# A change to a kernel

A Trainium2 kernel in raw Bass. Each change is traced through the code before it is run; then its result is given, and at the end why.

## The inputs

From the reference program:

~~~python
kernel_name = 'mk_perceiver_d1_seqx_r4_58ed81'
~~~

The reference program's inputs, by name, type and shape:

~~~text
x: float32 [16, 64, 256]
ctx_1024: float32 [16, 1601, 256]
L0_xattn_Wq: float32 [256, 1024]
L0_xattn_Wk: float32 [256, 1024]
L0_xattn_Wv: float32 [256, 1024]
L0_xattn_Wk_ip: float32 [256, 1024]
L0_xattn_Wv_ip: float32 [256, 1024]
L0_xattn_Wk_ap: float32 [256, 1024]
L0_xattn_Wv_ap: float32 [256, 1024]
L0_xattn_Wo: float32 [1024, 256]
L0_xattn_bo: float32 [256]
L0_xattn_rel_k: float32 [33, 64]
L0_xattn_rel_v: float32 [33, 64]
L0_xattn_alpha: float32 []
L0_xattn_beta: float32 []
L0_attn_w_attn: float32 [256, 768]
L0_attn_b_attn: float32 [768]
L0_attn_w_proj: float32 [256, 256]
L0_attn_b_proj: float32 [256]
L0_ffn_gate_w: float32 [8, 256]
L0_ffn_w1: float32 [8, 256, 256]
L0_ffn_b1: float32 [8, 256]
L0_ffn_w2: float32 [8, 256, 256]
L0_ffn_b2: float32 [8, 256]
L0_ffn_w3: float32 [8, 256, 256]
L0_ffn_b3: float32 [8, 256]
L0_ffn_sw1: float32 [512, 256]
L0_ffn_sw2: float32 [512, 256]
L0_ffn_sw3: float32 [256, 512]
~~~

## The kernel

This version passes the check below. Parts that the changes do not touch are left out, as marked.

~~~python
from contextlib import ExitStack
import math
import numpy as np
import concourse.bass as bass
from concourse import mybir
from concourse.alu_op_type import AluOpType as ALU
F32 = mybir.dt.float32
F16 = mybir.dt.float16
ACT = mybir.ActivationFunctionType
X = mybir.AxisListType.X
P = 128
B, NQ, D = 16, 64, 256
T = B * NQ
TT = T // P
KD = D // P
H, HD = 16, 64
INNER = H * HD
PAIRS = H // 2
TXT, IMG, CTX = 77, 16, 1601
TI = TXT + IMG
EVEN = TI // 16 * 16
AUD = CTX - TI
NCH = -(-AUD // P)
# ... lines 24 to 31 left out
SA, SW, SP = 16.0, 256.0, 4096.0
# ... lines 33 to 38 left out
def split_hi(act, hi, src, scale):
    return act.activation(hi, src, ACT.Copy, scale=scale)
def split_lo(dve, lo, src, hi, scale):
    return dve.scalar_tensor_tensor(out=lo, in0=src, scalar=scale, in1=hi, op0=ALU.mult, op1=ALU.subtract)
def split_hi_in_place(act, hi, src, scale, scaled):
    act.activation(src, src, ACT.Copy, scale=scale).then_inc(scaled[0], 1)
    act.wait_ge(*scaled)
    return act.activation(hi, src, ACT.Copy)
class Mem:
    def __init__(self, nc, ctx, side="left"):
        self.nc, self.ctx, self.side, self.sems = nc, ctx, side, []
    def sb(self, name, shape, dt=F32):
        return self.ctx.enter_context(self.nc.sbuf_tensor(name, shape, dt, side=self.side))
    def ps(self, name, shape, dt=F32):
        return self.ctx.enter_context(self.nc.psum_tensor(name, shape, dt))
    def sem(self, name):
        handle = self.ctx.enter_context(self.nc.semaphore(name))
        self.sems.append(handle)
        return handle
def make_identity(pool, ident, made):
    pool.memset(ident, 0.0).then_inc(made, 1)
    pool.wait_ge(made, 1)
    pool.affine_select(out=ident, in_=ident, compare_op=ALU.not_equal, fill=1.0, base=0,
                       pattern=[[-1, ident.shape[1]]], channel_multiplier=1).then_inc(made, 1)
class Norm:
    def __init__(self, m, name):
        self.stats = m.sb(name + "_stats", [P, TT, 6])
        self.mean_var = m.sb(name + "_mean_var", [P, TT, 2])
        self.rstd = m.sb(name + "_rstd", [P, TT])
        self.power = m.sb(name + "_power", [P, TT])
        self.stats_ready = m.sem(name + "_stats_ready")
        self.moments_ready = m.sem(name + "_moments_ready")
        self.rstd_ready = m.sem(name + "_rstd_ready")
        self.xn_ready = m.sem(name + "_xn_ready")
    def pool(self, pool):
        pool.memset(self.power[:, :], -0.5).then_inc(self.rstd_ready, 1)
        pool.wait_ge(self.moments_ready, TT)
        pool.tensor_scalar(self.rstd[:, :], self.mean_var[:, :, 1], EPS, None, ALU.add).then_inc(self.rstd_ready, 1)
        pool.wait_ge(self.rstd_ready, 2)
        pool.tensor_tensor(self.rstd[:, :], self.rstd[:, :], self.power[:, :], ALU.pow).then_inc(self.rstd_ready, 1)
    def tile_statistics(self, dve, x, t):
        dve.bn_stats(self.stats[:, t, :], x[:, t, :]).then_inc(self.stats_ready, 1)
    def moments(self, dve):
        for t in range(TT):
            dve.wait_ge(self.stats_ready, t + 1)
            dve.bn_aggr(self.mean_var[:, t, :], self.stats[:, t, :]).then_inc(self.moments_ready, 1)
    def normalize(self, dve, xn, x):
        dve.wait_ge(self.rstd_ready, 3)
        for t in range(TT):
            dve.tensor_scalar(xn[:, t, :], x[:, t, :], self.mean_var[:, t, 0:1], self.rstd[:, t:t + 1],
                              ALU.subtract, ALU.mult).then_inc(self.xn_ready, 1)
def weight_rows(w):
    return w.rearrange("(k p) n -> p k n", p=P)
class AudioWeights:
    def __init__(self, m):
        self.wkT = [m.sb(f"wkT_{n}", [P, PAIRS, D], F16) for n in "hl"]
        self.wv = [m.sb(f"wv_{n}", [P, KD, INNER], F16) for n in "hl"]
        self.gains = m.sb("gains", [P, 2])
class AudioContext:
    def __init__(self, m, ctx):
        self.nat = m.sb("ctx_nat", [P, B, D])
        self.loaded = m.sem("nat_loaded")
        self.ctx = ctx.rearrange("b j d -> (b j d)")
    def load(self, sp, at, tail_at):
        sp.dma_start(self.nat[:, 0:NCH - 1, :], self.ctx[bass.ds(at, (NCH - 1) * P * D)].rearrange("(p c d) -> p c d", p=P, d=D)).then_inc(self.loaded, 16)
        sp.dma_start(self.nat[0:TAIL, NCH - 1, :], self.ctx[bass.ds(tail_at, TAIL * D)].rearrange("(p d) -> p d", p=TAIL)).then_inc(self.loaded, 16)
    def load_first(self, sp):
        self.load(sp, TI * D, TI * D + (NCH - 1) * P * D)
class RelativeTables:
    def __init__(self, m):
        self.kT = [m.sb(f"relkT_{n}", [P, NREL], F16) for n in "hl"]
        self.far = m.sb("far", [P, 2, TXT])
class QueryDiagonals:
    def __init__(self, m, q):
        self.tiles = [[m.sb(f"q_diag_{n}{i}", [P, PAIRS, P], F16) for n in "hl"] for i in range(2)]
        self.rows = m.sb("q_rows", [P, 2, 2, PAIRS, NQ], F16)
        self.q = q
        self.zeroed = m.sem("q_diag_zeroed")
        self.loaded = m.sem("q_rows_loaded")
        self.ready = m.sem("q_diag_ready")
    def zero(self, pool):
        for parity in range(2):
            for s in range(2):
                pool.memset(self.tiles[parity][s][:, :, :], 0.0).then_inc(self.zeroed, 1)
    def load(self, sp, b):
        for s in range(2):
            sp.dma_start(self.rows[:, b % 2, s, :, :].rearrange("p m q -> p (m q)"), self.q[s, b]).then_inc(self.loaded, 16)
    def block(self, b, s, e):
        h = slice(e * HD, (e + 1) * HD)
        return self.tiles[b % 2][s][h, :, h], self.rows[h, b % 2, s, :, :]
class Front:
    def __init__(self, m):
        C, F = NCH * D, KD * PAIRS * P
        whole = m.sb("front", [P, 2 * B * PAIRS * NQ], F16)
        self.qT = [whole[:, s * B * PAIRS * NQ:(s + 1) * B * PAIRS * NQ].rearrange("p (b m q) -> p b m q", b=B, m=PAIRS) for s in range(2)]
# ... lines 134 to 139 stand in the diff
        self.csplit_hi, self.csplit_lo = m.sem("csplit_hi"), m.sem("csplit_lo")
def by_k(bank):
    return bank[:, 0:KD * P].rearrange("p (k q) -> p k q", k=KD)
def ctx_chunks(j):
    if 2 * j + 2 < NCH:
        return [(slice(0, P), slice(2 * j, 2 * j + 2))]
    return [(slice(0, P), slice(2 * j, 2 * j + 1)), (slice(0, TAIL), slice(2 * j + 1, 2 * j + 2))]
def project(nc, m, a, scr, x, ident, audio, rel, queries, context, front):
    qT = front.qT
    xn = m.sb("xn_a", [P, TT, D])
    xnT = [m.sb(f"xnT_a{s}", [P, KD, T], F16) for s in "hl"]
    ctx_ti = context.nat[0:TI, :, :]
    txtT = [m.sb(f"txtT_{s}", [P, KD, B, TXT], F16) for s in "hl"]
    imgT = [m.sb(f"imgT_{s}", [P, KD, B, IMG], F16) for s in "hl"]
    staged = [m.sb(f"staged{i}", [P, KD, INNER]) for i in range(2)]
    names = ["Wq", "Wk", "Wk_ip", "Wv", "Wv_ip"]
    W = {n: [m.sb(f"{n}_{s}", [P, KD, INNER], F16) for s in "hl"] for n in names[2:]}
    W["Wq"] = [w[:, :, :].rearrange("p m d -> p (m d)").rearrange("p (k n) -> p k n", k=KD) for w in audio.wkT]
    W["Wk"] = audio.wv
    loads = names + ["Wk_ap", "Wv_ap"]
    VB = 4
    KT = m.sb("KT", [P, B, 2, PAIRS, TI], F16)
# ... lines 162 to 168 left out
    norm = Norm(m, "norm_a")
# ... lines 170 to 189 left out
    NPREP = NCH // 2
    REL_BANK, FOLD_BANKS = 3, (1, 2, 3)
    XN, CT, Q, K = 0, TT // 2, TT // 2 + B // 2, TT // 2 + B // 2 + 2 * PAIRS
    G = 4
    NK = B // G + 1
# ... lines 195 to 197 left out
    block = m.ctx.enter_context(nc.Block())
    @block.sync
    def _(sp):
        sp.dma_start(x[:, :, :], a["x"].rearrange("(t b) q d -> (b q) t d", b=2)).then_inc(x_loaded, 16)
        for n, name in enumerate(loads):
            if n >= 2:
                sp.wait_ge(w_lo, n - 1)
            sp.dma_start(staged[n % 2][:, :, :], weight_rows(a[name])).then_inc(w_loaded[name], 16)
            if n == 0:
                for rows in (slice(0, EVEN), slice(EVEN, TI)):
                    sp.dma_start(ctx_ti[rows, :, :], a["ctx"][:, rows, :].rearrange("b j d -> j b d")).then_inc(ctx_loaded, 16)
            if n == 1:
# ... lines 210 to 212 left out
                for c, ab in enumerate(("alpha", "beta")):
                    sp.dma_start(audio.gains[:, c:c + 1], a[ab].rearrange("(a b) -> a b", a=1).broadcast_to([P, 1])).then_inc(ab_loaded, 16)
                sp.wait_ge(zeros_made, 1)
                for slot in range(4):
                    sp.dma_start(scr["skew_p"][slot], zeros[:, :]).then_inc(pads_stored, 16)
# ... lines 218 to 227 left out
        HALF = PAIRS // 2
        for half in range(2):
            sp.wait_ge(job_hi, K + (half + 1) * HALF * NK)
            sp.wait_ge(job_lo, K + (half + 1) * HALF * NK)
            for s in range(2):
                dst = scr["kt"].rearrange("b p (s m j) -> p b s m j", s=2, m=PAIRS)[:, :, s, half * HALF:(half + 1) * HALF, :]
                sp.dma_start(dst, KT[:, :, s, half * HALF:(half + 1) * HALF, :]).then_inc(kt_stored, 16)
        row = 0
        for c, (_, _, _, n) in enumerate(v_chunks):
# ... lines 237 to 255 left out
    def _(pool):
# ... lines 257 to 289 left out
        src = bank[:, (CT + g) % 8, 0:4 * TI].rearrange("p (k b j) -> p k b j", k=KD, b=2)
        return src[:, :, :, 0:TXT], src[:, :, :, TXT:TI]
    @block.tensor
    def _(pe):
# ... lines 294 to 338 left out
        for c, (name, src, at, rows) in enumerate(v_chunks):
# ... lines 340 to 368 left out
    def _(act):
        def hi(job, dst, src, scale):
# ... lines 371 to 392 left out
        for i in range(0, PAIRS):
            for n in range(NK):
                src, dst = (bank[:, (n + 4) % 8, 0:G * TXT], KT[:, n * G:(n + 1) * G, 0, :, 0:TXT]) if n < NK - 1 else \
# ... lines 396 to 400 left out
        for c, (_, _, _, rows) in enumerate(v_chunks):
# ... lines 402 to 415 left out
            elif g in range(PAIRS // 2):
                act.wait_ge(wk_turned, g + 1)
                src, dst = wk_job(g)
                split_hi(act, dst[0], src, SW).then_inc(wk_hi, 1)
            elif g == PAIRS // 2:
                act.wait_ge(w_loaded["Wv_ap"], 16)
                split_hi_in_place(act, audio.wv[0][:, :, :], staged[0][:, :, :], SW, (w_scaled, 6)).then_inc(w_hi, 1)
                act.wait_ge(v_loaded, 16)
                split_hi(act, v_heads[:, 0, :].rearrange("r (h d) -> r h d", h=H), v_rows[:, :].unsqueeze(1).broadcast_to([NREL, H, HD]), SA).then_inc(relv_hi, 1)
        act.wait_ge(ab_loaded, 32)
        act.activation(audio.gains[:, :], audio.gains[:, :], ACT.Tanh).then_inc(tanh_ready, 1)
        for p in range(PAIRS):
            act.wait_ge(front.fold_ready, p + 1)
            split_hi(act, front.qf[0][:, :, p, :], by_k(bank[:, FOLD_BANKS[p % 3], :]), SA / (SA * SW)).then_inc(front.fold_hi, 1)
    @block.vector
    def _(dve):
        def lo(job, dst, src, hi_, scale):
            dve.wait_ge(job_hi, job)
            split_lo(dve, dst, src, hi_, scale).then_inc(job_lo, 1)
# ... lines 435 to 440 left out
        dve.tensor_tensor(W[names[0]][1][:, :, :], staged[0][:, :, :], W[names[0]][0][:, :, :], ALU.subtract).then_inc(w_lo, 1)
# ... lines 442 to 450 left out
        for i in range(0, PAIRS // 4):
            for u in range(4):
                for n in range(2):
                    job = Q + 2 * u + n
                    dst = [q[:, n * (B // 2):(n + 1) * (B // 2), i * 4 + u, :] for q in qT]
                    lo(i * 8 + (job + 1), dst[1], bank[:, job % 8, :].rearrange("p (b q) -> p b q", q=NQ), dst[0], SCALE * SA / (SA * SW))
        for i in range(0, PAIRS):
            for n in range(NK):
                if n < NK - 1:
                    src, dst = bank[:, (n + 4) % 8, 0:G * TXT], [KT[:, n * G:(n + 1) * G, s, :, 0:TXT] for s in range(2)]
                else:
                    src, dst = bank[:, (n + 4) % 8, 0:B * IMG], [KT[:, :, s, :, TXT:TI] for s in range(2)]
                dst = [d[:, :, bass.ds(i, 1), :].squeeze(2) for d in dst]
# ... lines 464 to 466 left out
        for c, (_, _, _, rows) in enumerate(v_chunks):
            if c >= VB:
                dve.wait_ge(v_stored[c % VB], 16 * (c // VB))
            for n in range(2):
                job = V + 2 * c + n
                io = [v_out[c % VB][0:rows, s, n * 512:(n + 1) * 512] for s in range(2)]
                lo(job + 1, io[1], bank[0:rows, (4 + (job - V) % 5) % 8, :], io[0], SA / (SA * SW))
            g = c - NPREP
            if c < NPREP:
                dve.wait_ge(front.csplit_hi, c + 1)
                for ps, cs in ctx_chunks(c):
                    ins = split_lo(dve, front.ctx_s[1][ps, cs, :], context.nat[ps, cs, :], front.ctx_s[0][ps, cs, :], SA)
                ins.then_inc(front.csplit_lo, 1)
            elif g in range(PAIRS // 2):
                dve.wait_ge(wk_hi, g + 1)
                src, dst = wk_job(g)
                split_lo(dve, dst[1], src, dst[0], SW).then_inc(wk_lo, 1)
            if g == 0:
                dve.wait_ge(queries.zeroed, 4)
                dve.wait_ge(queries.loaded, 64)
            if g in (0, 1, 2, 3):
                for e in range(2):
                    dst, src = queries.block(g // 2, g % 2, e)
                    dve.tensor_copy(dst, src).then_inc(queries.ready, 1)
            if g == PAIRS // 2:
                dve.wait_ge(relv_hi, 1)
                split_lo(dve, v_heads[:, 1, :].rearrange("r (h d) -> r h d", h=H), v_rows[:, :].unsqueeze(1).broadcast_to([NREL, H, HD]),
                         v_heads[:, 0, :].rearrange("r (h d) -> r h d", h=H), SA).then_inc(relv_lo, 1)
        for p in range(PAIRS):
            dve.wait_ge(front.fold_hi, p + 1)
            split_lo(dve, front.qf[1][:, :, p, :], by_k(bank[:, FOLD_BANKS[p % 3], :]), front.qf[0][:, :, p, :], SA / (SA * SW)).then_inc(front.fold_lo, 1)
        dve.wait_ge(tanh_ready, 1)
# ... lines 499 to 505 stand in the diff
    ctx_s = [front.ctx_s, [m.sb(f"ctx_{s}1", [P, NCH, D], F16) for s in "hl"]]
    ctxT = [front.ctxT, [m.sb(f"ctxT_{s}1", [P, NCH, KD, P], F16) for s in "hl"]]
    qf = front.qf
    prob = m.sb("prob", [P, AUD])
    prob_s = [[m.sb(f"prob_{s}{i}", [P, NCH * P], F16) for s in "hl"] for i in range(2)]
    PT = [[m.sb(f"probT_{s}{i}", [P, NCH, P], F16) for s in "hl"] for i in range(2)]
    BD = queries.tiles
    u_sb = m.sb("u_sb", [P, D])
    UT = [m.sb(f"uT_{s}", [P, KD, P], F16) for s in "hl"]
# ... lines 515 to 527 left out
    PTt = [m.sb(f"tprobT_{s}", [KV, 2, 512], F16) for s in "hl"]
# ... lines 529 to 546 left out
    u_ready, rden_ready, u_normed = m.sem("u_ready"), m.sem("rden_ready"), m.sem("u_normed")
# ... lines 548 to 552 left out
    csplit_hi, csplit_lo = front.csplit_hi, front.csplit_lo
# ... lines 554 to 560 left out
    block = m.ctx.enter_context(nc.Block())
# ... lines 562 to 564 left out
    LAST = B * PAIRS
# ... lines 566 to 583 left out
    def _(sp):
# ... lines 585 to 597 left out
        def store_scores(b, half):
            sp.wait_ge(ext_ready, 2 * (2 * b + half + 1))
            sp.dma_start(scr["skew_r"][b, half], ext[half][:, :, :].rearrange("q x m -> q (x m)")).then_inc(ext_stored, 16)
# ... lines 601 to 619 left out
        def turn_high(r):
            if r == 0:
                sp.wait_ge(pad_zeroed, 4)
            if r >= 2:
                sp.wait_ge(u_ready, r - 1)
# ... lines 625 to 629 left out
        def turn_ctx(b, j):
            if b == 1 and j == 0:
                sp.wait_ge(ctx_pad_zeroed, 4)
            sp.wait_ge(csplit_lo, b * NPREP + j + 1)
            for s in range(2):
                sp.dma_start_transpose(ctxT[b % 2][s][:, 2 * j:2 * j + 2, :, :].rearrange("d c k j -> d (c k) j"),
                                       ctx_s[b % 2][s][:, 2 * j:2 * j + 2, :].rearrange("j c d -> j (c d)")).then_inc(ctxt_loaded[j // 2], 16)
        sp.dma_start(Vb[TI:KV, :, :].rearrange("j s n -> j (s n)"), scr["relv"]).then_inc(relv_loaded, 16)
# ... lines 638 to 643 left out
        def body(b, parity, left):
# ... lines 645 to 649 left out
            prepared = (b + 2) * NPREP
            for p in range(PAIRS):
# ... lines 652 to 656 left out
                if r + 2 < LAST:
# ... lines 658 to 662 left out
                if r + 2 < LAST:
                    turn_low(r + 2)
                for j in pieces_at(r)[2]:
                    turn_ctx(b + 1, j)
                if p == 1 and b:
                    sp.wait_ge(td_ready, 2 * b)
                    load_v(vt_at, vi_at)
                if p == 2 and left:
                    sp.wait_ge(ta_ready, 2 * b + 2)
                    load_kt(kt_at)
                if p == 2 and left > 1:
# ... lines 674 to 679 stand in the diff
        batches(sp, body)
    @block.gpsimd
    def _(pool):
        for s in range(2):
            pool.memset(ctx_s[1][s][96:P, NCH - 1, :], 0.0).then_inc(ctx_pad_zeroed, 1)
        pool.wait_ge(ctx_pad_zeroed, 4)
        for i in range(2):
            for s in range(2):
                pool.memset(prob_s[i][s][:, AUD:NCH * P], 0.0).then_inc(pad_zeroed, 1)
        pool.memset(OT[:, :, :], 0.0).then_inc(ot_added, 1)
        def prob_lo(r):
            if r >= 2:
                pool.wait_ge(pt_loaded[r % 2], 32 * (r // 2))
            hi, lo = prob_s[r % 2]
            for n, c in enumerate(HALVES):
                pool.wait_ge(psplit_hi, 2 * r + n + 1)
                pool.tensor_tensor(lo[:, c], prob[:, c], hi[:, c], ALU.subtract).then_inc(psplit_lo, 1)
        def extend(b, half):
            n = 2 * b + half + 1
            t = ext[half]
            pool.wait_ge(ext_mid, n)
            pool.tensor_copy(t[:, 0:REL0, :], t[:, REL0:REL0 + 1, :].broadcast_to([P, REL0, 4])).then_inc(ext_ready, 1)
            pool.tensor_copy(t[:, REL1:EXT, :], t[:, REL1 - 1:REL1, :].broadcast_to([P, EXT - REL1, 4])).then_inc(ext_ready, 1)
        def shift(b, half):
# ... lines 704 to 706 left out
            pool.tensor_tensor(text, text, tmax[:, 0, :].unsqueeze(1).broadcast_to([P, TXT, 4]), ALU.subtract).then_inc(ts_ready, 1)
            pool.tensor_tensor(image, image, tmax[:, 1, :].unsqueeze(1).broadcast_to([P, IMG, 4]), ALU.subtract).then_inc(ts_ready, 1)
        def add_relative(b, half):
# ... lines 710 to 712 left out
            pool.tensor_tensor(text, text, Rq[half][:, :, :], ALU.add).then_inc(r_added, 1)
        def scale(b, half):
# ... lines 715 to 718 left out
            pool.tensor_tensor(text, text, tsum[:, 0, :].unsqueeze(1).broadcast_to([P, TXT, 4]), ALU.mult).then_inc(tp_ready, 1)
            pool.tensor_tensor(image, image, tsum[:, 1, :].unsqueeze(1).broadcast_to([P, IMG, 4]), ALU.mult).then_inc(tp_ready, 1)
# ... lines 721 to 723 left out
            pool.tensor_tensor(far_prob[:, :, :, :], text.unsqueeze(1).broadcast_to([P, 2, TXT, 4]),
                               rel.far[:, :, :].unsqueeze(3).broadcast_to([P, 2, TXT, 4]), ALU.mult).then_inc(far_ready, 1)
# ... lines 726 to 742 left out
    def _(pe):
# ... lines 744 to 837 left out
        def body(b, parity, left):
            for p in range(PAIRS):
                r = b * 8 + p
                if p == 0:
                    pe.wait_ge(csplit_lo, (b + 1) * NPREP)
                prob_ctx(r, parity, 0)
                if left:
                    if p == 0:
                        pe.wait_ge(queries.ready, (b + 2) * 4)
# ... lines 847 to 866 left out
    def _(act):
# ... lines 868 to 879 left out
        def u_hi(r):
            act.wait_ge(ut_ready, r + 1)
            split_hi(act, UT[0][:, :, :], M0_k, SA).then_inc(ut_hi, 1)
# ... lines 883 to 886 left out
        def fold_hi_(count, p, bank=M0):
            act.wait_ge(fold_ready, count)
            split_hi(act, qf[0][:, :, p, :], by_k(bank), SA / (SA * SW)).then_inc(fold_hi, 1)
# ... lines 890 to 893 left out
        def body(b, parity, left):
            for p in range(PAIRS):
                r = b * 8 + p
                if r + 2 < LAST:
                    prob_exp(r + 2)
                if left:
                    fold_hi_((b + 1) * 8 + (p + 1), p)
                if r + 2 < LAST:
# ... lines 902 to 908 left out
                if p in TURN_AT:
                    half = TURN_AT.index(p)
                    act.wait_ge(tc_ready, 2 * b + half + 1)
                    split_hi(act, PTt[0][:, half, :], M1[0:KV, :], SP).then_inc(ptt_hi, 1)
                u_hi(r)
                turned, target, pieces = pieces_at(r + 1)
                for j in pieces:
                    if j == 0:
# ... lines 917 to 922 stand in the diff
                    act.wait_ge(queries.loaded, (b + 3) * 32)
                    for e in range(2):
                        dst, src = queries.block(b + 2, half, e)
                        act.activation(dst, src, ACT.Copy).then_inc(queries.ready, 1)
                if p in MAX_AT:
                    half = MAX_AT.index(p)
                    act.wait_ge(ts_ready, 2 * (2 * b + half + 1))
                    act.activation(tprob[half][:, 0:TI, :], tprob[half][:, 0:TI, :], ACT.Exp).then_inc(te_ready, 1)
        batches(act, body)
    @block.vector
    def _(dve):
        def row_max(r, n):
            dve.wait_ge(scores_ready, r * 3 + (n + 1))
            dve.tensor_reduce(maxes[:, n:n + 1], S[:, n, 0:width(n)], X, ALU.max).then_inc(maxes_ready, 1)
            if n == SB - 1:
# ... lines 938 to 940 left out
                dve.tensor_scalar(negmax[:, :], top[:, :], -1 / (SA * SA), math.log(SP), ALU.mult, ALU.add).then_inc(negmax_ready, 1)
        def u_lo(r):
            dve.wait_ge(ut_hi, r + 1)
            split_lo(dve, UT[1][:, :, :], M0_k, UT[0][:, :, :], SA).then_inc(ut_lo, 1)
        def u_norm(r, p):
# ... lines 946 to 948 left out
            dve.wait_ge(u_ready, r + 1)
            dve.tensor_scalar(u_sb[:, :], Ub[:, 0:D], rden[:, 0:1], gains[:, 1:2], ALU.mult, ALU.mult).then_inc(u_normed, 1)
        def add_heads(b, pairs, src, scale):
            for e in range(2):
                h = slice(e * HD, (e + 1) * HD)
                dst = OT[h, pairs, bass.ds(b * NQ, NQ)]
                ins = dve.scalar_tensor_tensor(out=dst, in0=src[h, :, h], scalar=scale, in1=dst, op0=ALU.mult, op1=ALU.add)
            return ins
        def add_audio(b, r, p):
# ... lines 958 to 960 left out
            add_heads(b, slice(p, p + 1), M0[:, 0:P].unsqueeze(1), 1 / (SA * SW)).then_inc(ot_added, 1)
        def fold_lo_(count, p, bank=M0):
            dve.wait_ge(fold_hi, count)
            split_lo(dve, qf[1][:, :, p, :], by_k(bank), qf[0][:, :, p, :], SA / (SA * SW)).then_inc(fold_lo, 1)
        def ctx_lo(count, j, parity):
            hi, lo = ctx_s[parity]
# ... lines 967 to 969 left out
            ins.then_inc(csplit_lo, 1)
# ... lines 971 to 974 left out
        def text_sums(b, half):
# ... lines 976 to 978 left out
            dve.tensor_reduce(tsum[:, 1, :], tprob[half][:, TXT:TI, :].rearrange("p x m -> p m x"), X, ALU.add).then_inc(tsum_ready, 1)
# ... lines 980 to 983 left out
        def text_ends(b, half):
            dve.wait_ge(far_ready, 2 * b + half + 1)
            ends = tprob[half][:, TI:KV:NREL - 1, :]
            dve.tensor_reduce(ends, far_prob[:, :, :, :].rearrange("p c x m -> p c m x"), X, ALU.add).then_inc(ends_ready, 1)
        def text_add(b, half, r):
            dve.wait_ge(td_ready, 2 * b + half + 1)
            dve.wait_ge(ot_added, r + 1)
            add_heads(b, slice(4 * half, 4 * half + 4), M2[:, :].rearrange("p (q c) -> p q c", q=4), 1 / (SP * SA)).then_inc(text_added, 1)
        def text(b, r, p):
            if p in TURN_AT:
                half = TURN_AT.index(p)
                dve.wait_ge(ptt_hi, 2 * b + half + 1)
                split_lo(dve, PTt[1][:, half, :], M1[0:KV, :], PTt[0][:, half, :], SP).then_inc(ptt_lo, 1)
# ... lines 997 to 1001 left out
            for n in range(SB):
                row_max(r, n)
        for n in range(SB):
            row_max(2, n)
        def body(b, parity, left):
            for p in range(PAIRS):
                r = b * 8 + p
# ... lines 1009 to 1014 stand in the diff
                    text_max(b, MAX_AT.index(p))
                if p - 1 in SUMS_AT:
                    text_ends(b, SUMS_AT.index(p - 1))
                if left:
                    fold_lo_((b + 1) * 8 + (p + 1), p)
                u_norm(r, p)
                text(b, r, p)
                follows = r + 3 < LAST
                if follows:
                    row_max(r + 3, 0)
                u_lo(r)
                if follows:
                    row_max(r + 3, 1)
                add_audio(b, r, p)
# ... lines 1029 to 1097 stand in the diff
            dve.scalar_tensor_tensor(out=x[:, t, :], in0=bank[:, t, 0:D], scalar=1 / (SA * SW), in1=x[:, t, :],
                                     op0=ALU.mult, op1=ALU.add).then_inc(x_ready, 1)
            dve.wait_ge(x_ready, t + 1)
            norm.tile_statistics(dve, x, t)
# ... lines 1102 to 1110 stand in the diff
            mm.then_inc(y_ready, 1)
class TurnedTokens:
    def __init__(self, m, name, bank):
        self.T = [m.sb(f"{name}_T{s}", [P, KD, T], F16) for s in "hl"]
        self.bank = bank
        self.ready, self.hi, self.lo = m.sem(name + "_turned"), m.sem(name + "_T_hi"), m.sem(name + "_T_lo")
    def tensor(self, pe, xn, xn_ready, ident):
        for g in range(TT // 2):
            pe.wait_ge(xn_ready, 2 * g + 2)
            for k in range(KD):
                for t in range(2):
                    at = (2 * k + t) * P
                    mm = pe.transpose(self.bank[:, g, at:at + P], xn[:, 2 * g + t, k * P:(k + 1) * P], ident[:, :])
            mm.then_inc(self.ready, 1)
    def io(self, g, s):
        return self.T[s][:, :, g * 2 * P:(g + 1) * 2 * P], self.bank[:, g, :].rearrange("p (k t) -> p k t", k=KD)
    def scalar(self, act):
        for g in range(TT // 2):
            act.wait_ge(self.ready, g + 1)
            split_hi(act, *self.io(g, 0), SA).then_inc(self.hi, 1)
    def vector(self, dve):
        for g in range(TT // 2):
            dve.wait_ge(self.hi, g + 1)
            dst, src = self.io(g, 1)
            split_lo(dve, dst, src, self.io(g, 0)[0], SA).then_inc(self.lo, 1)
def self_attention(nc, m, a, x, weights, norm, next_norm, ident, used):
    SH, SHD, G = 16, D // 16, 8
# ... lines 1138 to 1141 left out
    wp = [m.sb(f"w_proj_{s}", [P, KD, D], F16) for s in "hl"]
# ... lines 1143 to 1156 left out
    oT = [m.sb(f"self_oT_{s}", [P, KD, T], F16) for s in "hl"]
    swapped = [m.sb(f"xn_b_swapped_{s}", [P, KD, T], F16) for s in "hl"]
# ... lines 1159 to 1175 left out
    xb_ready, y_ready, y_added = m.sem("xb2_ready"), m.sem("self_y_ready"), m.sem("x2_ready")
    block = m.ctx.enter_context(nc.Block())
# ... lines 1178 to 1180 left out
    def _(sp):
        sp.dma_start(b_rows[:, :], a["b_attn"][0:2 * D].rearrange("(m p) -> m p", p=P)).then_inc(b_loaded, 16)
        sp.dma_start(b_v[:, :], a["b_attn"][2 * D:3 * D].rearrange("(o n) -> o n", o=1).broadcast_to([P, D])).then_inc(bv_loaded, 16)
        sp.dma_start(b_p[:, :], a["b_proj"].rearrange("(o n) -> o n", o=1).broadcast_to([P, D])).then_inc(bp_loaded, 16)
        sp.dma_start(wp_f[:, :, :], weight_rows(a["w_proj"])).then_inc(wp_loaded, 16)
        for sem in used:
            sp.sem_clear(sem)
    @block.gpsimd
    def _(pool):
        pool.memset(spread[:, :], 1.0).then_inc(mask_ready, 1)
        pool.wait_ge(mask_ready, 1)
        pool.affine_select(out=spread[:, :], in_=spread[:, :], compare_op=ALU.is_ge, fill=0.0, base=0,
                           pattern=[[-SHD, G]], channel_multiplier=1).then_inc(mask_ready, 1)
        pool.wait_ge(mask_ready, 2)
        pool.affine_select(out=spread[:, :], in_=spread[:, :], compare_op=ALU.is_ge, fill=0.0, base=SHD - 1,
                           pattern=[[SHD, G]], channel_multiplier=-1).then_inc(mask_ready, 1)
        pool.memset(vd[:, :, :, :, :], 0.0).then_inc(vd_cleared, 1)
        pool.wait_ge(mask_ready, 3)
        pool.wait_ge(qk_out, NQK)
        for u in range(TT * NG):
            t, g = divmod(u, NG)
            if u >= AHEAD:
                pool.wait_ge(s_ready, u - (AHEAD - 1))
            for e in range(2):
                k = qk[:, NG + g, (2 * t + e) * NQ:(2 * t + e + 1) * NQ]
                pool.tensor_tensor(kd[(2 * u + e) % (2 * AHEAD)][:, :, :], k.unsqueeze(1).broadcast_to([P, G, NQ]),
                                   spread[:, :].unsqueeze(2).broadcast_to([P, G, NQ]), ALU.mult).then_inc(kd_ready, 1)
            if u == 0:
                pool.wait_ge(norm.xn_ready, TT)
                pool.wait_ge(bp_loaded, 16)
                pool.tensor_tensor(x[:, :, :], x[:, :, :], b_p[:, :].unsqueeze(1).broadcast_to([P, TT, D]), ALU.add).then_inc(xb_ready, 1)
        next_norm.pool(pool)
    @block.tensor
    def _(pe):
        turned.tensor(pe, xn, norm.xn_ready, ident)
# ... lines 1216 to 1222 stand in the diff
                pe.wait_ge(qk_out, job - 2)
            if job == 0:
                pe.wait_ge(bias_ready, 1)
            for k in range(KD):
                mm = mm3(pe, bank[:, 4 + job % 3, :], [x_[:, k, c * P:(c + 1) * P] for x_ in w],
                         [x_[:, k, n * 512:(n + 1) * 512] for x_ in turned.T], k == 0, k == KD - 1)
            mm.then_inc(qk_ready, 1)
        for job in range(2 * TT):
# ... lines 1231 to 1235 left out
            for k in range(KD):
                lhs = [x_[:, k, t * P:(t + 1) * P] for x_ in (swapped if other else turned.T)]
                mm = mm3(pe, bank[:, job % 2, 0:D], lhs, [x_[:, k, 2 * D:3 * D] for x_ in w], k == 0, k == KD - 1)
            mm.then_inc(v_ready, 1)
        def scores(u):
# ... lines 1241 to 1244 left out
            for e in range(2):
                h = slice(e * NQ, (e + 1) * NQ)
# ... lines 1247 to 1297 left out
    def _(act):
# ... lines 1299 to 1329 left out
    def _(dve):
# ... lines 1331 to 1333 left out
        for src, dst in zip(turned.T, swapped):
            src, dst = [v[:, :, :].rearrange("p k (t e q) -> p (k t) e q", e=2, q=NQ) for v in (src, dst)]
# ... lines 1336 to 1391 left out
def experts(nc, m, a, x, norm, out, ident):
    E, HID, SHID = 8, 256, 512
    KH, KS = HID // P, SHID // P
    HALF = T // 2
# ... lines 1396 to 1398 left out
    gate = [m.sb(f"gate_{s}", [P, KD, E], F16) for s in "hl"]
# ... lines 1400 to 1403 left out
    before = m.sb("before", [P, E, E])
# ... lines 1405 to 1410 left out
    wT = [m.sb(f"gate_T{s}", [E, T], F16) for s in "hl"]
# ... lines 1412 to 1415 left out
    we = [[m.sb(f"expert_{s}{i}", [P, 3, KD, HID], F16) for s in "hl"] for i in range(2)]
    sf = m.sb("shared_f", [P, 3, 1024])
    ws = [m.sb(f"shared_w_{s}", [P, 3, 1024], F16) for s in "hl"]
    ta = [m.sb(f"ta{i}", [P, KH, HALF]) for i in range(2)]
    tb = [m.sb(f"tb{i}", [P, KH, HALF]) for i in range(2)]
    hT = [[m.sb(f"hT_{s}{i}", [P, KH, HALF], F16) for s in "hl"] for i in range(2)]
    acc = m.sb("acc", [P, KD, T])
    sg = m.sb("shared_prod", [P, KS, HALF])
    sh = [m.sb(f"shared_prod_{s}", [P, KS, HALF], F16) for s in "hl"]
# ... lines 1425 to 1445 left out
    block = m.ctx.enter_context(nc.Block())
# ... lines 1447 to 1459 left out
    def _(sp):
        sp.dma_start(sf[:, 0, :].rearrange("p (j d) -> p j d", j=KS), a["sw1"].rearrange("(j p) d -> p j d", p=P)).then_inc(shared_loaded, 16)
        sp.dma_start(sf[:, 1, :].rearrange("p (j d) -> p j d", j=KS), a["sw2"].rearrange("(j p) d -> p j d", p=P)).then_inc(shared_loaded, 16)
        sp.dma_start(sf[:, 2, :].rearrange("p (k i) -> p k i", k=KD), a["sw3"].rearrange("(k p) i -> p k i", p=P)).then_inc(shared_loaded, 16)
        sp.dma_start(gate_rows[:, :], a["gate_w"]).then_inc(gate_loaded, 16)
        for n, b in enumerate(("b1", "b2", "b3")):
            sp.dma_start(bias_rows[n * E * KH:(n + 1) * E * KH, :], a[b].rearrange("e (k p) -> (e k) p", p=P)).then_inc(bias_loaded, 16)
        def load_expert(at, parity):
            for n, w in enumerate(names):
                flat = a[w].rearrange("e h d -> (e h d)")[bass.ds(at, HID * D)]
                sp.dma_start(wf[parity][:, n, :, :], flat.rearrange("(k p d) -> p k d", k=KH, p=P)).then_inc(wf_loaded[parity], 16)
        load_expert(0, 0)
        load_expert(HID * D, 1)
        for i in range(0, E // 2 - 1):
            for parity in range(2):
                at = i * (2 * HID * D) + (parity + 2) * HID * D
                sp.wait_ge(we_lo, i * 6 + (3 * parity + 3))
                load_expert(at, parity)
        for t in range(TT):
            sp.wait_ge(fin_added, t + 1)
            sp.dma_start(out.rearrange("(t b) q d -> (b q) t d", b=2)[:, t, :], xn[:, t, :]).then_inc(stored, 16)
        sp.wait_ge(stored, 16 * TT)
    @block.gpsimd
    def _(pool):
        pool.memset(select[:, :, :], 0.0).then_inc(consts, 1)
        pool.wait_ge(consts, 1)
        pool.affine_select(out=select[:, :, :], in_=select[:, :, :], compare_op=ALU.not_equal, fill=1.0, base=0,
                           pattern=[[-1, E], [0, P]], channel_multiplier=1).then_inc(consts, 1)
        pool.wait_ge(consts, 2)
        pool.memset(before[:, :, :], 1.0).then_inc(consts, 1)
        pool.wait_ge(consts, 3)
        pool.affine_select(out=before[:, :, :], in_=before[:, :, :], compare_op=ALU.is_gt, fill=0.0, base=0,
                           pattern=[[1, E], [-1, E]], channel_multiplier=0).then_inc(consts, 1)
        pool.wait_ge(consts, 4)
        pool.wait_ge(gstep, 6)
        pool.tensor_tensor(equal[:, :, :, :].rearrange("p t e j -> p t (e j)"), equal[:, :, :, :].rearrange("p t e j -> p t (e j)"),
                          before[:, :, :].rearrange("p e j -> p (e j)").unsqueeze(1).broadcast_to([P, TT, E * E]), ALU.mult).then_inc(rank_step, 1)
        pool.wait_ge(rank_step, 1)
        pool.tensor_tensor(above[:, :, :, :].rearrange("p t e j -> p (t e j)"), above[:, :, :, :].rearrange("p t e j -> p (t e j)"),
                          equal[:, :, :, :].rearrange("p t e j -> p (t e j)"), ALU.add).then_inc(rank_step, 1)
        pool.wait_ge(sz_out, 2 * KD)
        def body(u, e, half, parity, very_last, last):
            at = acc[:, :, half * HALF:(half + 1) * HALF]
            pool.wait_ge(yt_ready, u + 2)
            pool.tensor_tensor(at, at, tb[half][:, :, :], ALU.add).then_inc(acc_ready, 1)
        units(pool, body)
# ... lines 1506 to 1513 left out
    def _(pe):
# ... lines 1515 to 1564 left out
        for n, (src, at) in enumerate(((gs, 6), (mask, 4))):
# ... lines 1566 to 1633 left out
    def _(act):
# ... lines 1635 to 1692 left out
    def _(dve):
# ... lines 1694 to 1697 left out
        for job in range(6):
            dve.wait_ge(ws_hi, job + 1)
            dst = shared_turn(job)[1]
# ... lines 1701 to 1735 left out
        split_lo(dve, wT[1][:, :], bank[0:E, 6:8, :].rearrange("p a b -> p (a b)"), wT[0][:, :], SP).then_inc(gT_lo, 1)
        for job in range(NT2):
            e, n = divmod(job, 2)
            dve.wait_ge(mb_ready, job + 1)
            dve.tensor_scalar(MB[:, e, n * HALF:(n + 1) * HALF], bank[:, M_BANK[job % 3], :], 1 / (SA * SW), None, ALU.mult).then_inc(mb_out, 1)
        def weights_lo(e, parity, which):
            for n in which:
                dve.wait_ge(we_hi, e * 3 + (n + 1))
                split_lo(dve, we[parity][1][:, n, :, :], bank[:, 4 + (3 * parity + n) % 2, :].rearrange("p (k c) -> p k c", k=KD),
                         we[parity][0][:, n, :, :], SW).then_inc(we_lo, 1)
# ... lines 1746 to 1751 left out
        def weigh(u, e, half, first):
# ... lines 1753 to 1766 left out
            split_lo(dve, hT[half][1][:, :, :], ta[half][:, :, :], hT[half][0][:, :, :], SA).then_inc(h_lo, 1)
# ... lines 1768 to 1771 left out
        def body(u, e, half, parity, very_last, last):
            if not (last and parity == 1):
                weights_lo(e + 1, 1 - parity, (0, 1) if half == 0 else (2,))
            if not very_last:
                ne, nhalf, _ = next_of(e, half, parity)
# ... lines 1777 to 1784 left out
        for t in range(TT):
            dve.wait_ge(fin_ready, t + 1)
            dve.tensor_tensor(xn[:, t, :], bank[:, t, 0:D], x[:, t, :], ALU.add).then_inc(fin_added, 1)
INPUTS = {"x": "x", "ctx": "ctx_1024", "Wq": "L0_xattn_Wq", "Wk": "L0_xattn_Wk", "Wv": "L0_xattn_Wv",
          "Wk_ip": "L0_xattn_Wk_ip", "Wv_ip": "L0_xattn_Wv_ip", "Wk_ap": "L0_xattn_Wk_ap", "Wv_ap": "L0_xattn_Wv_ap",
          "Wo": "L0_xattn_Wo", "bo": "L0_xattn_bo", "rel_k": "L0_xattn_rel_k", "rel_v": "L0_xattn_rel_v",
          "alpha": "L0_xattn_alpha", "beta": "L0_xattn_beta", "w_attn": "L0_attn_w_attn", "b_attn": "L0_attn_b_attn",
# ... lines 1792 to 1794 left out
def perceiver_layer(nc, a, out):
    scr = {
        "q": nc.dram_tensor("q_scratch", [2, B, P, PAIRS * NQ], F16).ap(),
        "kt": nc.dram_tensor("kt_scratch", [B, P, 2 * PAIRS * TI], F16).ap(),
        "v": nc.dram_tensor("v_scratch", [B * TI, 2 * INNER], F16).ap(),
        "skew_r": nc.dram_tensor("skew_score_scratch", [B, 2, P, 4 * EXT], F32).ap(),
# ... lines 1801 to 1803 left out
    with ExitStack() as whole:
        m = Mem(nc, whole)
        ident = m.sb("ident", [P, P])
        x = m.sb("x_res", [P, TT, D])
        norm_c = Norm(m, "norm_c")
        used = []
        def phase(f, *args):
            with ExitStack() as ctx:
                own = Mem(nc, ctx)
                f(nc, own, *args)
# ... lines 1814 to 1831 stand in the diff
    from concourse.bass_utils import run_bass_kernel_spmd
    nc = bacc.Bacc("TRN2", target_bir_lowering=False, num_devices=1)
    arrays, a = {}, {}
    for name, key in INPUTS.items():
        v = np.ascontiguousarray(inputs[key])
        v = v.reshape(1) if v.ndim == 0 else v
        arrays["in_" + name] = v
        a[name] = nc.dram_tensor("in_" + name, v.shape, mybir.dt.from_np(v.dtype), kind="ExternalInput").ap()
    out = nc.dram_tensor("out_x", [B, NQ, D], F32, kind="ExternalOutput").ap()
# ... lines 1841 to 1843 left out
~~~

## The check

Each version is built for the chip and then run in the instruction-level simulator with its race detector on. The run must end, and the outputs must be finite and agree with the reference within bounds. A version can fail by a data race, a semaphore race, a deadlock, NaN or inf, wrong values, a read of memory that it has not written, or a refusal by the build. The simulator fills memory that was never written with NaN and refuses most reads of bytes that still belong to an earlier tile.

## Change 1, to the kernel above

~~~diff
--- before.py
+++ after.py
@@ -134,6 +134,8 @@
         self.ctx_s = [whole[:, s * C:(s + 1) * C].rearrange("p (c d) -> p c d", c=NCH) for s in range(2)]
         self.ctxT = [whole[:, (2 + s) * C:(3 + s) * C].rearrange("p (c k j) -> p c k j", c=NCH, k=KD) for s in range(2)]
         self.qf = [whole[:, 4 * C + s * F:4 * C + (s + 1) * F].rearrange("p (k m q) -> p k m q", k=KD, m=PAIRS) for s in range(2)]
+        self.late_wo = [t.rearrange("p c k j -> p (c k j)")[:, 0:PAIRS * D].rearrange("p (m n) -> p m n", m=PAIRS) for t in self.ctxT]
+        self.late_attn = [t.rearrange("p c d -> p (c d)")[:, 0:KD * 3 * D].rearrange("p (k n) -> p k n", k=KD) for t in self.ctx_s]
         self.pad_zeroed = m.sem("ctx_pad_zeroed")
         self.fold_ready, self.fold_hi, self.fold_lo = m.sem("fold_ready"), m.sem("fold_hi"), m.sem("fold_lo")
         self.ctxt_loaded = [m.sem(f"ctxT_loaded{n}") for n in range(SB)]
@@ -499,7 +501,7 @@
         gains = audio.gains
         dve.tensor_scalar(gains[:, 0:1], gains[:, 0:1], 1.0, None, ALU.add)
         dve.tensor_scalar(gains[:, 1:2], gains[:, 1:2], 1.0, 1 / SA, ALU.add, ALU.mult)
-def cross_attention(nc, m, scr, OT, audio, rel, queries, context, front, ident):
+def cross_attention(nc, m, a, scr, OT, audio, rel, queries, context, front, late, ident):
     NPREP = NCH // 2
     wkT, wv, gains = audio.wkT, audio.wv, audio.gains
     nat, nat_loaded = context.nat, context.loaded
@@ -674,6 +676,9 @@
                     if b:
                         sp.wait_ge(queries.ready, (b + 2) * 4)
                     queries.load(sp, b + 2)
+                if p == 0 and not left:
+                    sp.wait_ge(csplit_lo, B * NPREP)
+                    late.load(sp, a)
                 if p == 5 and left > 1:
                     sp.wait_ge(csplit_lo, prepared)
                     context.load(sp, nat_at, nat_tail_at)
@@ -917,6 +922,10 @@
                         act.wait_ge(nat_loaded, (target + 1) * 32)
                         act.wait_ge(ctx_pad_zeroed, 4)
                     ctx_hi(j, turned)
+                if p and not left:
+                    if p == 1:
+                        act.wait_ge(u_ready, LAST - PAIRS)
+                    late.scalar(act, p - 1)
                 if p in QUERIES_AT and left > 1:
                     half = QUERIES_AT.index(p)
                     act.wait_ge(ta_ready, 2 * b + 2)
@@ -1009,6 +1018,8 @@
                 turned, target, pieces = pieces_at(r)
                 for j in pieces:
                     ctx_lo(target * NPREP + j + 1, j, turned)
+                if p > 1 and not left:
+                    late.vector(dve, p - 2)
                 if p in SUMS_AT:
                     text_sums(b, SUMS_AT.index(p))
                 if p in MAX_AT:
@@ -1029,69 +1040,60 @@
                 if follows:
                     row_max(r + 3, 2)
             if not left:
+                late.vector(dve, late.PIECES - 1)
                 text_add(b, 1, b * 8 + PAIRS)
         batches(dve, body)
 class OutputWeights:
-    def __init__(self, m):
-        self.wo_f = m.sb("wo_f", [P, PAIRS, D])
-        self.wo = [m.sb(f"wo_{s}", [P, PAIRS, D], F16) for s in "hl"]
-        self.bo = m.sb("bo", [P, D])
-        self.wo_loaded, self.bo_loaded = m.sem("wo_loaded"), m.sem("bo_loaded")
-        self.wo_scaled = m.sem("wo_scaled")
-        self.wo_hi, self.wo_lo, self.xb_ready = m.sem("wo_hi"), m.sem("wo_lo"), m.sem("xb_ready")
+    def __init__(self, m, nat, front):
+        self.wo_f, self.bo, self.wo = nat[:, 0:PAIRS, :], nat[:, PAIRS, :], front.late_wo
+        self.w_f = nat[:, PAIRS + 1:PAIRS + 7, :].rearrange("p (k c) d -> p k (c d)", k=KD)
+        self.w = front.late_attn
+        self.loaded, self.hi, self.lo = m.sem("late_weights_loaded"), m.sem("late_weights_hi"), m.sem("late_weights_lo")
+        self.xb_ready = m.sem("xb_ready")
+    PIECES = 7
+    def piece(self, i):
+        if i < 4:
+            at = slice(2 * i, 2 * i + 2)
+            return self.wo_f[:, at, :], [w[:, at, :] for w in self.wo]
+        at = slice((i - 4) * D, (i - 3) * D)
+        return self.w_f[:, :, at], [w[:, :, at] for w in self.w]
     def load(self, sp, a):
-        sp.dma_start(self.wo_f[:, :, :], a["Wo"].rearrange("(m p) n -> p m n", p=P)).then_inc(self.wo_loaded, 16)
-        sp.dma_start(self.bo[:, :], a["bo"].rearrange("(o n) -> o n", o=1).broadcast_to([P, D])).then_inc(self.bo_loaded, 16)
+        sp.dma_start(self.wo_f, a["Wo"].rearrange("(m p) n -> p m n", p=P)).then_inc(self.loaded, 16)
+        sp.dma_start(self.w_f, weight_rows(a["w_attn"])).then_inc(self.loaded, 16)
+        sp.dma_start(self.bo, a["bo"].rearrange("(o n) -> o n", o=1).broadcast_to([P, D])).then_inc(self.loaded, 16)
     def pool(self, pool, x):
-        pool.wait_ge(self.bo_loaded, 16)
-        pool.tensor_tensor(x[:, :, :], x[:, :, :], self.bo[:, :].unsqueeze(1).broadcast_to([P, TT, D]), ALU.add).then_inc(self.xb_ready, 1)
-        pool.wait_ge(self.wo_hi, 1)
-        pool.tensor_tensor(self.wo[1][:, :, :], self.wo_f[:, :, :], self.wo[0][:, :, :], ALU.subtract).then_inc(self.wo_lo, 1)
-    def scalar(self, act):
-        act.wait_ge(self.wo_loaded, 16)
-        split_hi_in_place(act, self.wo[0][:, :, :], self.wo_f[:, :, :], SW, (self.wo_scaled, 1)).then_inc(self.wo_hi, 1)
-class SelfWeights:
-    def __init__(self, m):
-        self.w_f = m.sb("w_attn_f", [P, KD, 3 * D])
-        self.w = [m.sb(f"w_attn_{s}", [P, KD, 3 * D], F16) for s in "hl"]
-        self.loaded, self.hi, self.lo = m.sem("w_attn_loaded"), m.sem("w_attn_hi"), m.sem("w_attn_lo")
-    def load(self, sp, a):
-        sp.dma_start(self.w_f[:, :, :], weight_rows(a["w_attn"])).then_inc(self.loaded, 16)
-    def scalar(self, act):
-        act.wait_ge(self.loaded, 16)
-        split_hi(act, self.w[0][:, :, :], self.w_f[:, :, :], SW).then_inc(self.hi, 1)
-    def vector(self, dve):
-        dve.wait_ge(self.hi, 1)
-        split_lo(dve, self.w[1][:, :, :], self.w_f[:, :, :], self.w[0][:, :, :], SW).then_inc(self.lo, 1)
-def cross_output(nc, m, a, OT, x, weights, self_weights, norm):
+        pool.tensor_tensor(x[:, :, :], x[:, :, :], self.bo.unsqueeze(1).broadcast_to([P, TT, D]), ALU.add).then_inc(self.xb_ready, 1)
+    def scalar(self, act, i):
+        if i == 0:
+            act.wait_ge(self.loaded, 48)
+        src, dst = self.piece(i)
+        split_hi(act, dst[0], src, SW).then_inc(self.hi, 1)
+    def vector(self, dve, i):
+        src, dst = self.piece(i)
+        dve.wait_ge(self.hi, i + 1)
+        split_lo(dve, dst[1], src, dst[0], SW).then_inc(self.lo, 1)
+def cross_output(nc, m, OT, x, weights, norm):
     O = [m.sb(f"O_{s}", [P, PAIRS, T], F16) for s in "hl"]
     bank = m.ps("out_bank", [P, TT, 512])
     o_hi, o_lo = m.sem("o_hi"), m.sem("o_lo")
     y_ready, x_ready = m.sem("y_ready"), m.sem("x1_ready")
     block = m.ctx.enter_context(nc.Block())
-    QUARTER = T // 4
-    @block.sync
-    def _(sp):
-        weights.load(sp, a)
-        self_weights.load(sp, a)
+    EIGHTH = T // 8
     @block.gpsimd
     def _(pool):
         weights.pool(pool, x)
         norm.pool(pool)
     @block.scalar
     def _(act):
-        weights.scalar(act)
-        for h in range(4):
-            c = slice(h * QUARTER, (h + 1) * QUARTER)
+        for h in range(8):
+            c = slice(h * EIGHTH, (h + 1) * EIGHTH)
             split_hi(act, O[0][:, :, c], OT[:, :, c], SA).then_inc(o_hi, 1)
-        self_weights.scalar(act)
     @block.vector
     def _(dve):
-        for h in range(4):
-            c = slice(h * QUARTER, (h + 1) * QUARTER)
+        for h in range(8):
+            c = slice(h * EIGHTH, (h + 1) * EIGHTH)
             dve.wait_ge(o_hi, h + 1)
             split_lo(dve, O[1][:, :, c], OT[:, :, c], O[0][:, :, c], SA).then_inc(o_lo, 1)
-        self_weights.vector(dve)
         dve.wait_ge(weights.xb_ready, 1)
         for t in range(TT):
             dve.wait_ge(y_ready, t + 1)
@@ -1102,9 +1104,8 @@
         norm.moments(dve)
     @block.tensor
     def _(pe):
-        pe.wait_ge(weights.wo_lo, 1)
         for t in range(TT):
-            pe.wait_ge(o_lo, t // 2 + 1)
+            pe.wait_ge(o_lo, t + 1)
             for k in range(PAIRS):
                 mm = mm3(pe, bank[:, t, 0:D], [o[:, k, t * P:(t + 1) * P] for o in O], [w[:, k, :] for w in weights.wo],
                          k == 0, k == PAIRS - 1)
@@ -1216,7 +1217,6 @@
         pe.wait_ge(b_loaded, 16)
         pe.transpose(bank[:, 4, 0:4], b_rows[:, :], ident[0:4, 0:4]).then_inc(bias_turned, 1)
         pe.wait_ge(turned.lo, TT // 2)
-        pe.wait_ge(weights.lo, 1)
         for job in range(NQK):
             c, n = divmod(job, 2)
             if job >= 3:
@@ -1814,18 +1814,20 @@
                 used.extend(own.sems)
         with ExitStack() as attending:
             keep = Mem(nc, attending)
+            r = Mem(nc, attending, "right")
+            context, front = AudioContext(r, a["ctx"]), Front(r)
+            late = OutputWeights(r, context.nat, front)
             with ExitStack() as streaming:
                 s = Mem(nc, streaming, "right")
-                audio, context = AudioWeights(s), AudioContext(s, a["ctx"])
-                rel, queries, front = RelativeTables(s), QueryDiagonals(s, scr["q"]), Front(s)
+                audio, rel, queries = AudioWeights(s), RelativeTables(s), QueryDiagonals(s, scr["q"])
                 phase(project, a, scr, x, ident, audio, rel, queries, context, front)
                 OT = keep.sb("OT", [P, PAIRS, T])
-                phase(cross_attention, scr, OT, audio, rel, queries, context, front, ident)
+                phase(cross_attention, a, scr, OT, audio, rel, queries, context, front, late, ident)
                 used.extend(s.sems)
-            out_weights = OutputWeights(keep)
-            norm_b, self_weights = Norm(keep, "norm_b"), SelfWeights(keep)
-            phase(cross_output, a, OT, x, out_weights, self_weights, norm_b)
-            phase(self_attention, a, x, self_weights, norm_b, norm_c, ident, used)
+            used.extend(r.sems)
+            norm_b = Norm(keep, "norm_b")
+            phase(cross_output, OT, x, late, norm_b)
+            phase(self_attention, a, x, late, norm_b, norm_c, ident, used)
         phase(experts, a, x, norm_c, out, ident)
 def kernel(**inputs):
     import concourse.bacc as bacc
~~~

### Trace

1. The hunks in order.
 - `Front.__init__`: adds views `late_wo` on both `ctxT` and `late_attn` on both `ctx_s`.
 - `cross_attention` signature: gains `a` and `late`.
 - SP body: at `p == 0 and not left`, waits `csplit_lo`, then `late.load`.
 - ACT body: at `p` 1 to 7 of the last batch, `late.scalar(act, p - 1)`, with a `u_ready` wait at p 1.
 - DVE body: at p 2 to 7, `late.vector(dve, p - 2)`; after the loop, the last piece.
 - `OutputWeights`/`SelfWeights`: merged, stored in `context.nat` and `Front`; semaphores `loaded`, `hi`, `lo`, `xb_ready`.
 - `cross_output`: no SP program, no weight splits, eight column pieces of O, PE waits `o_lo` t+1.
 - `self_attention`: PE wait on `weights.lo` removed.
 - `perceiver_layer`: `context`, `front` and `late` move to a right-side `Mem` `r` that lives for `attending`; `used` gains `r.sems`.

2. Shapes. TI = 93, AUD = 1508, NCH = 12, NPREP = 6. In `Front`, C = 3072 and F = 2048, so 4C + 2F = 16384, exactly the width of `whole`. `late_wo` takes 8·256 = 2048 of 3072 columns of each `ctxT`; `late_attn` takes 2·768 = 1536 of 3072 of each `ctx_s`. Neither reaches `qf`. `nat` has 16 rows of 256: `wo_f` is 0 to 7, `bo` is 8, `w_f` is 9 to 14, viewed as [P, 2, 768], which merges contiguous dims. Pieces 0 to 3 cover `Wo` by two m each; pieces 4 to 6 cover columns 0:256, 256:512 and 512:768 of `w_attn`. Seven pieces equal `PIECES = 7`. All fits, without overlap.

3. Does the load overwrite `nat` while it is still read? The readers are `ctx_hi` on ACT and `ctx_lo` on DVE. `split_lo(dve, front.ctx_s[1][ps, cs, :], context.nat[ps, cs, :], ...)` counts `csplit_lo` 1 to 6 for batch 0, and the body uses `ctx_lo(target * NPREP + j + 1, j, turned)`, so batch 15 ends at 15·6 + 6 = 96. SP waits `csplit_lo, B * NPREP` = 96. Each lo follows its hi, so the ACT reads are covered too. The last context load is issued where `left > 1`, at b = 13 for batch 15, and its data is split before 96. PE already waits `(b + 1) * NPREP` = 96 at p 0 of b = 15, so the count is reached without anything from the new code. Closed.

4. Do the f16 halves overwrite context that PE still reads? Batch 15 has parity 1, and `ctx_s = [front.ctx_s, [m.sb(...)...]]` puts it in the local tiles. Batch 14 is the last user of `front.ctx_s` and `front.ctxT`. ACT at p 1 waits `u_ready, LAST - PAIRS` = 120. `u_norm` waits `u_ready, r + 1`, so 120 means r = 0 to 119 are summed, the whole of batch 14. The Trainium skill says on its TensorE page that matmuls start and complete in program order, so the earlier score matmuls of r 119, whose exponentials feed that sum, have also read `ctxT[0]`. The DMA transposes out of `ctx_s[0]` fed those scores, so they have landed. Fold writes into `qf` use other columns. ACT's write is ordered; DVE's lo follows through `dve.wait_ge(self.hi, i + 1)`. The scores for r 122 to 127 read `ctxT[1]`.

5. Can ACT consume weights half landed? Three DMAs share `loaded`, and `act.wait_ge(self.loaded, 48)` waits for all three increments of 16. The Trainium skill warns in its DMA page that an intermediate value says nothing about which bytes landed; 48 is the total, so it is not intermediate. `w_f` and `bo` are covered by the same wait. Closed.

6. Can ACT and DVE wait on each other in the last batch? First trip: SP issues the load at p 0 after `turn_low(122)`, whose probabilities come from ACT's `prob_exp(122)` at p 0, before ACT reaches p 1. ACT at p 1 has passed `u_hi(121)`, which needs DVE's `u_norm` of p 1; then it does piece 0, `hi` = 1. DVE at p 2 waits `hi` 1. Middle: DVE at p 4 does piece 2 and waits 3, which ACT gives at p 3 after `u_hi(123)`; that needs DVE only through p 3. Last: ACT at p 7 gives 7, and DVE waits 7 after its loop. DVE's own `u_lo(r)` of p-1 already needed `ut_hi` from ACT at p-1, so the new edge only adds instructions that follow `u_hi` there, and those have no further wait after piece 0. ACT's `MAX_AT` wait lies after the late piece. `pieces_at` is left out, but batch 15 has no successor to split. No cycle appears.

7. Operands. The ACT copy is SBUF fp32 to SBUF f16, [P, 2, 256]. `split_lo` has two SBUF inputs both starting at partition 0, so the Trainium skill's Vector page on inputs in different quadrants does not bite. `Wo` formerly was scaled in place so that pool could subtract; now `split_lo` multiplies by SW itself and both halves carry SW. DVE's scale of `1 / (SA * SW)` still fits. DMA sources: `Wo` as (m p) n with m = 8, `w_attn` as [P, 2, 768], `bo` broadcast to [P, 256]. All destinations match.

8. Removed waits. Pool reads `bo` in `cross_output` with no wait; ACT saw `loaded` 48 in the preceding Block. PE reads `wo` without `wo_lo`, and later `w` without `lo`; ACT and DVE wrote both in the Block of `cross_attention`. Is the crossing ordered? `OT`, written by DVE in `cross_attention`, is read at once by `split_hi(act, O[0][:, :, c], OT[:, :, c], SA)` with no wait in the printed lines, so the code's Blocks carry cross-engine order at their ends. DVE's weight writes precede the final `text_add` on the same DVE queue, and ACT's precede those through `hi`, so they lie on the same side of it. `xb_ready` is still waited on by DVE before `x` is changed.

9. `o_lo`: EIGHTH = 128 columns, one tile t. DVE makes 8 increments; PE at t = 0 waits 1 and at t = 7 waits 8, reading `t * P:(t + 1) * P`. Exactly covered.

10. Semaphores. `used.extend(r.sems)` runs before the `self_attention` phase, so its SP clears `csplit_lo`, `loaded`, `hi`, `lo` and `xb_ready` there. Does anything there still wait on one? The only such printed wait was `pe.wait_ge(weights.lo, 1)`, and it is removed. Without that removal the clear would strand PE. `norm_b` belongs to `keep` and is not cleared. The total of semaphores drops from nine to four in these classes.

11. Space. During `project` and `cross_attention` the right side holds the same tensors as before, reordered. Afterwards `nat` (16384 B) and `front` (32768 B) stay, 49152 B, against 29 KiB of weight tiles gone: wo_f 8, wo 8, bo 1, w_f 6, w 6. The net is +19 KiB in the two later phases, when the other streaming tiles are free. `cross_output` is small: OT 32 KiB, O 32 KiB, x 8 KiB. The `self_attention` total cannot be formed from the printed lines. Streaming tiles are stacked after `r` and freed before it, so the stack order holds.

12. `weights.w` of `self_attention` is now a list of views indexed `[:, k, cols]` as before. Columns 2D:3D come from piece 6, the one split after the DVE loop and before the Block ends.

13. Weighing: no fault was found. The riskiest access is ACT's write into `front.ctxT`/`front.ctx_s` while batch 15 runs; `act.wait_ge(u_ready, LAST - PAIRS)` and the odd parity of batch 15 close it. The residual doubt is the unsummed space of `self_attention` and the hidden lines there. The forecast is a pass.

Verdict before the run: it passes the check (chance of passing: 88 in 100).

### Result

The version passed the check. It also gave the right result on a Trainium2 chip.

## Why change 1 passed

A near version failed with a semaphore race:

~~~text
SemaphoreRace: SP (I-21829) clears semaphore 116:late_weights_lo from 7 to 0 and is not ordered after PE (I-21924)'s wait for it >= 1, which this update can make false again: on hardware the wait may pass before that, after it, or never.
~~~

From that version to this one:

~~~diff
--- before.py
+++ after.py
@@ -1218,5 +1218,4 @@
         pe.transpose(bank[:, 4, 0:4], b_rows[:, :], ident[0:4, 0:4]).then_inc(bias_turned, 1)
         pe.wait_ge(turned.lo, TT // 2)
-        pe.wait_ge(weights.lo, 1)
         for job in range(NQK):
             c, n = divmod(job, 2)
~~~

The change makes the late weights' semaphores live in `r`, and `used.extend(r.sems)` hands them to `self_attention`, whose SP program runs `for sem in used: sp.sem_clear(sem)`. There `late_weights_lo` stands at 7, one per piece. Any wait on it inside that phase that is not ordered with the clear races with the clear.

The only printed one was `pe.wait_ge(weights.lo, 1)`, before the PE job loop, and this version deletes it. The near version kept it. Its message says SP clears `late_weights_lo` "from 7 to 0" and is "not ordered after PE (I-21924)'s wait for it >= 1": the wait could pass before the clear, after it, or never. The two versions differ in that line alone. The message states the rule.

The data needs no such wait there: DVE makes all seven `late.vector` splits in `cross_attention`, two Blocks earlier. In the passing kernel the same wait was safe because `SelfWeights(keep)` put its semaphore in `keep`, and the printed lines extend `used` from `s.sems` and from `own.sems` only, never `keep`.

The other exposed place is ACT's write over batch 14's context tiles, held by `act.wait_ge(u_ready, LAST - PAIRS)`, which is 120.

The trace in hindsight. The forecast was right. Step 10 decided it: it saw that `used` now holds the late semaphores and that the removed PE wait was the only printed one left exposed. Its "Without that removal the clear would strand PE" is too certain; the message says the wait may pass before the clear, after it, or never.

Step 6's "ACT at p 1 has passed `u_hi(121)`" holds on recount: at p 1 the row is 15·8 + 1 = 121, and `u_hi(r)` stands before the late piece.

Step 8 inferred from `OT` that a Block's end orders the engines; step 6 left `pieces_at` unseen. The run settles the space doubt of step 11 and those orderings for the simulator; the chip run gave right values.

To carry over. When semaphores move to an owner whose list a later phase clears, look for every wait on them inside that clearing phase, and check that each is either ordered before the clear or gone, with its data already ordered by earlier phases.
